# A change to a kernel

A Trainium2 kernel in raw Bass. Each change is traced through the code before it is run; then its result is given, and at the end why.

## The inputs

From the reference program:

~~~python
kernel_name = 'mk_xattn_ffn_d1_seqx_r4_b0bbc6'
~~~

The reference program's inputs, by name, type and shape:

~~~text
x: float32 [16, 128, 1024]
ctx_4096: float32 [16, 128, 1024]
L0_xattn_Wq: float32 [128, 128]
L0_xattn_bq: float32 [128]
L0_xattn_Wk: float32 [128, 128]
L0_xattn_bk: float32 [128]
L0_xattn_Wv: float32 [128, 128]
L0_xattn_bv: float32 [128]
L0_xattn_Wo: float32 [128, 128]
L0_xattn_bo: float32 [128]
L0_ffn_w1: int32 [22016, 64]
L0_ffn_s1: float32 [44032]
L0_ffn_w2: int32 [22016, 64]
L0_ffn_s2: float32 [44032]
L0_ffn_w3: int32 [22016, 64]
L0_ffn_s3: float32 [44032]
~~~

## The kernel

This version passes the check below. Parts that the changes do not touch are left out, as marked.

~~~python
import concourse.bass as bass
from concourse import mybir
from contextlib import ExitStack
def kernel_body(nc, x, ctx_in, wq, bq, wk, bk, wv, bv, wo, bo, w1, s1, w2, s2, w3, s3, out):
    fp32, fp16, i32 = mybir.dt.float32, mybir.dt.float16, mybir.dt.int32
    ALU, ACT, AX = mybir.AluOpType, mybir.ActivationFunctionType, mybir.AxisListType
    B, D, L = x.shape
    P = 128
    H = 8
    LH = L // H
    HH = H // 2
    HL = HH * LH
    G = 64
    F = w1.shape[0] * 2 * G // L
    NT = -(-F // P)
    LAST = F - (NT - 1) * P
    K = L // P
    T = B * D
    TW = 512
    TS = T // TW
    TOK = TW // P
    YG = TOK * L // 512
    GT = TS * YG
    ROWG = F // G
    MB = L // (2 * P)
    EPS = 1e-5
    SCALE = float(LH) ** -0.5
    XS = 10
    WS = 11
    HSH = 13
    TINY = 2.0 ** -40
    LAG = YG + 2
    with ExitStack() as stack:
        def sb(name, shape, dt):
            return stack.enter_context(nc.sbuf_tensor(name, shape, dt))
        def sem(name):
            return stack.enter_context(nc.semaphore(name))
# ... lines 38 to 43 left out
        q_int = sb("q_int", [P, 2, L], i32)
        w_nat16 = sb("w_nat16", [P, 2, 2, L], fp16)
        s1_sb = sb("s1_sb", [P, NT - 1, 2 * K], fp32)
        s3_sb = sb("s3_sb", [P, NT - 1, 2 * K], fp32)
        s31_sb = sb("s31_sb", [P, 2 * K], fp32)
        s2_sb = sb("s2_sb", [P, 2 * MB, ROWG + 1], fp32)
        ident = sb("ident", [P, P], fp32)
        ident16 = sb("ident16", [P, P], fp16)
        wT = sb("wT", [P, 4, P], fp32)
        bq_row = sb("bq_row", [P, P], fp32)
        bk_row = sb("bk_row", [P, P], fp32)
        bv_col = sb("bv_col", [P, 1], fp32)
        bo_col = sb("bo_col", [P, 1], fp32)
        neg_half = sb("neg_half", [P, 1], fp32)
        smax = sb("smax", [P, 3], fp32)
        smax31 = sb("smax31", [P, 1], fp32)
        smax_all = sb("smax_all", [P, 3], fp32)
        pow2 = sb("pow2", [P, 3], fp32)
        winv = sb("winv", [P, 3], fp32)
        prod = sb("prod", [P, 1], fp32)
        a_scale = sb("a_scale", [P, 1], fp32)
        h_scale = sb("h_scale", [P, 1], fp32)
        y_scale = sb("y_scale", [P, 1], fp32)
# ... lines 67 to 84 left out
        ctx = [part(0, 1), part(1, 1)]
        vbuf = [part(2, 1), part(3, 1)]
        xn, qT, kT, prob, wop, x2 = (part(n, 1) for n in range(4, 10))
        w_nat = part(9, 1)
# ... lines 89 to 99 left out
        bank = [stack.enter_context(nc.psum_tensor(f"bank{n}", [P, 512], fp32)) for n in range(8)]
        q_ps, k_ps, v_ps, s_ps = bank[0:2], bank[2:4], bank[4:6], bank[6:8]
        wop_ps, y_ps, t_ps = bank[0:2], bank[2:4], bank[4:6]
        a_ps, b_ps, o_ps, end_ps = [bank[0], bank[2]], [bank[1], bank[3]], bank[4:6], bank[6:8]
        s_scales = sem("s_scales")
        s_proj_in = sem("s_proj_in")
        s_bias_in = sem("s_bias_in")
# ... lines 107 to 109 left out
        s_bias = sem("s_bias")
        s_smax = sem("s_smax")
        s_smax31 = sem("s_smax31")
        s_smax_all = sem("s_smax_all")
        s_pow = sem("s_pow")
        s_sc = sem("s_sc")
# ... lines 116 to 120 left out
        s_q, s_k, s_v = sem("s_q"), sem("s_k"), sem("s_v")
# ... lines 122 to 145 left out
        def after(eng, s, count):
            if not (type(count) is int and count <= 0):
                eng.wait_ge(s, count)
        def num(at):
            return 2 * at[0] + at[1]
        def nxt(at):
            return (at[0], 1) if at[1] == 0 else (at[0] + 1, 0)
        def prv(at):
            return (at[0], 0) if at[1] == 1 else (at[0] - 1, 1)
        END = ((NT - 1) // 2, 1)
        def is_end(at):
            return type(at[0]) is int and at == END
        def mat(at, m):
            if is_end(at) and m == 2:
                return 3 * NT - 2, 0, (3 * NT - 2) // 2
            return 3 * num(at) + m, (3 * at[1] + m) % 2, 3 * at[0] + (3 * at[1] + m) // 2
# ... lines 162 to 166 left out
        def _(sp):
            def load_batch(at):
                b = num(at)
                after(sp, s_mv1, b - 1)
                sp.dma_start(acc[:, bass.ds(b, 1), :], x[bass.ds(b, 1)].rearrange("b s l -> s b l")).then_inc(x_in[at[1]], 16)
                after(sp, s_v, 2 * (b - 1))
                sp.dma_start(ctx[at[1]], ctx_in[bass.ds(b, 1)].rearrange("b s l -> s (b l)")).then_inc(c_in[at[1]], 16)
            def load_weights(at, m):
                n, slot, _ = mat(at, m)
                i = num(at)
                dst = raw[:, slot, :]
                after(sp, s_unp, n - 1)
                if m < 2:
                    src = w1_rows if m == 0 else w3_rows
                    d = dst[:, 0:K * G].rearrange("p (c j) -> p c j", c=K)
                    half = K // 2
                    if is_end(at):
                        for rows, w in ((d[0:LAST], w3_rows), (d[LAST:P], w1_rows)):
                            sp.dma_start(rows, w[i * P:F]).then_inc(raw_in[slot], 16)
                    else:
                        for c in (0, half):
                            sp.dma_start(d[:, c:c + half, :], src[bass.ds(i * P, P), c:c + half, :]).then_inc(raw_in[slot], 16)
                else:
                    d = dst.rearrange("p (m r j) -> p m r j", m=MB, r=3)
                    first = ROWG // 2 + i
                    sp.dma_start(d[:, :, 0:1, :], w2_rows[:, :, bass.ds(i, 1), :]).then_inc(raw_in[slot], 16)
                    if is_end(at):
                        sp.dma_start(d[:, :, 1:2, :], w2_rows[:, :, first:first + 1, :]).then_inc(raw_in[slot], 16)
                    else:
                        sp.dma_start(d[:, :, 1:3, :], w2_rows[:, :, bass.ds(first, 2), :]).then_inc(raw_in[slot], 16)
            load_batch((0, 0))
            load_batch((0, 1))
            load_weights((0, 0), 0)
            load_weights((0, 0), 1)
            with sp.Fori(1, B // 2) as u:
                load_batch((u, 0))
                load_batch((u, 1))
            load_weights((0, 0), 2)
            with sp.Fori(0, (NT - 2) // 2) as u:
                for at in ((u, 1), (u + 1, 0)):
                    for m in range(3):
                        load_weights(at, m)
            load_weights(END, 0)
            load_weights(END, 2)
            with sp.Fori(0, B) as b:
                sp.wait_ge(s_acc_end, 2 * (b + 1))
                sp.dma_start(out[bass.ds(b, 1)].rearrange("b s l -> s b l"), acc[:, bass.ds(b, 1), :]).then_inc(s_out, 16)
            sp.wait_ge(s_out, 16 * B)
        @block.gpsimd
        def _(pool):
# ... lines 217 to 223 left out
            def gate():
                nc.gpsimd.tensor_tensor(gate_pool[:, :], neg_half[:, :], neg_half[:, :], ALU.add)
# ... lines 226 to 231 left out
            def rstd_1(at):
                rstd(num(at), s_ln1, ln1, s_rstd1, rstd1, s_nb1, nb1, s_xn)
            def rstd_2(at):
                rstd(num(at), s_ln2, ln2, s_rstd2, rstd2, s_nb2, nb2, s_x2)
            def scale_prob(at):
                b = num(at)
                for hf in range(2):
                    pool.wait_ge(s_rinv, 2 * b + hf + 1)
                    p = prob[:, hf * HL:(hf + 1) * HL].rearrange("p (h e) -> p h e", h=HH)
                    r = rinv[:, hf * HH:(hf + 1) * HH].unsqueeze(2).to_broadcast([P, HH, LH])
                    nc.gpsimd.tensor_tensor(p, p, r, ALU.mult).then_inc(s_prob, 1)
            def att_step(at, first=False, ahead=True):
                if not first:
                    rstd_2(prv(at))
                scale_prob(at)
                if ahead:
                    rstd_1(nxt(nxt(at)))
            def split(at, m):
                n, slot, _ = mat(at, m)
                f = q_int[:, slot, :].bitcast(fp32)
                pool.wait_ge(s_wf, n + 1)
                before, tile = ((m + 1) % 3, num(at) + m // 2) if not is_end(at) or m < 2 else (2, num(at))
                after(pool, w_in[before], 16 * tile)
                gate()
                nc.gpsimd.tensor_scalar(w_nat16[:, slot, 0, :], f, 1.0, 1.0, ALU.mult, ALU.mult).then_inc(s_whi, 1)
                pool.wait_ge(s_whi, n + 1)
                nc.gpsimd.tensor_tensor(w_nat16[:, slot, 1, :], f, w_nat16[:, slot, 0, :], ALU.subtract).then_inc(s_wlo, 1)
            def h_low(at, t):
                n = TS * num(at) + t
                o = t * TW
                pool.wait_ge(s_hhi, n + 1)
                nc.gpsimd.tensor_tensor(h_lo[at[1]][:, o:o + TW], h32[t % 2], h_hi[at[1]][:, o:o + TW],
                                        ALU.subtract).then_inc(s_hlo, 1)
            def ffn_step(at):
                for t in range(TS):
                    if t < 3 and not (t == 1 and is_end(nxt(at))):
                        split(nxt(at), t)
                    h_low(at, t)
            rstd_1((0, 0))
            rstd_1((0, 1))
            att_step((0, 0), first=True)
            pool.wait_ge(s_smax, 5)
            nc.gpsimd.partition_all_reduce(smax_all[:, :], smax[:, :], P, bass.bass_isa.ReduceOp.max).then_inc(s_smax_all, 1)
            att_step((0, 1))
            split((0, 0), 0)
            split((0, 0), 1)
            with pool.Fori(1, B // 2 - 1) as u:
                att_step((u, 0))
                att_step((u, 1))
            last = B // 2 - 1
# ... lines 282 to 298 left out
        def _(act):
# ... lines 300 to 337 left out
            def att_step(at, first=False, last=False, ahead=True):
                exps(at)
                if not first:
                    norm_2(prv(at))
                if not last:
                    copy_v(nxt(at))
                if not first:
                    x_high(prv(at))
                copy_wop(at)
                if ahead:
                    norm_1(nxt(nxt(at)))
            def weight_slot(at, m):
                n, slot, _ = mat(at, m)
                i = num(at)
                if m < 2:
                    after(act, s_ab, TS * (i - 1))
                    dst = w13[at[1]][:, 2 * m * L:2 * (m + 1) * L]
                else:
                    after(act, s_y, GT * (i - 1))
                    dst = w2T[at[1]]
                act.wait_ge(s_wlo, n + 1)
                nc.scalar.sem_inc(s_turn, 1)
                act.dma_start(dst.rearrange("p (c r) -> p c r", r=P), w_nat16[:, slot, :, :].rearrange("p h l -> p (h l)"),
                              transpose=True).then_inc(w_in[m], 16)
# ... lines 362 to 370 left out
            def h_high(at, t):
                rows = slice(0, LAST if is_end(at) else P)
                act.wait_ge(s_h, TS * num(at) + t + 1)
                after(act, s_y, GT * (num(at) - 1))
                nc.scalar.activation(h_hi[at[1]][rows, t * TW:(t + 1) * TW], h32[t % 2][rows], ACT.Copy).then_inc(s_hhi, 1)
            def ffn_step(at):
                for t in range(TS):
                    silu(at, t)
                    if t == 0:
                        weight_slot(at, 2)
                    elif t < 3 and not is_end(at) and not (t == 2 and is_end(nxt(at))):
                        weight_slot(nxt(at), t - 1)
                    h_high(at, t)
            with nc.allow_non_contiguous_dma(reason="biases and scales, once"):
                for n, w in enumerate((wq, wk, wv, wo)):
                    act.dma_start(w_nat[:, n * P:(n + 1) * P], w).then_inc(s_proj_in, 16)
                act.dma_start(bq_row[:, :], bq.rearrange("(a o) -> a o", a=1).to_broadcast([P, P])).then_inc(s_bias_in, 16)
                act.dma_start(bk_row[:, :], bk.rearrange("(a o) -> a o", a=1).to_broadcast([P, P])).then_inc(s_bias_in, 16)
                act.dma_start(bv_col[:, :], bv.rearrange("(o a) -> o a", a=1)).then_inc(s_bias_in, 16)
                act.dma_start(bo_col[:, :], bo.rearrange("(o a) -> o a", a=1)).then_inc(s_bias_in, 16)
                full = (NT - 1) * P
                for s, s_sb, half in ((s1, s1_sb, slice(LAST, P)), (s3, s3_sb, slice(0, LAST))):
                    rows = s.rearrange("(h g) -> h g", g=2 * K)
                    act.dma_start(s_sb[:, :, :], rows[0:full].rearrange("(i p) g -> p i g", p=P)).then_inc(s_scales, 16)
                    act.dma_start(s31_sb[half, :], rows[full:F]).then_inc(s_scales, 16)
                pairs = s2.rearrange("(m p r k) -> m p r k", p=P, r=2, k=ROWG)
                for m in range(MB):
                    act.dma_start(s2_sb[:, 2 * m:2 * m + 2, 0:ROWG], pairs[m]).then_inc(s_scales, 16)
            act.wait_ge(s_projT, 4)
            for n in range(4):
                nc.scalar.activation(wT[:, n, :], bank[6][:, n * P:(n + 1) * P], ACT.Copy).then_inc(s_proj, 1)
            act.wait_ge(s_bias_in, 16 * 4)
            norm_1((0, 0))
            copy_v((0, 0))
# ... lines 405 to 440 left out
        def _(pe):
            def cols(n, w=P):
                return slice(n * w, (n + 1) * w)
            def project(at):
                b = num(at)
                pe.wait_ge(c_in[at[1]], 16 * (at[0] + 1))
                for hf in range(2):
                    after(pe, s_res, 2 * (b - 2) + hf + 1)
                    for h in range(HH):
                        mm = nc.tensor.matmul(k_ps[hf][:, cols(h)], ctx[at[1]][:, cols(hf * HH + h)], wT[:, 1, :], start=True, stop=True)
                    mm.then_inc(s_k, 1)
                for hf in range(2):
                    after(pe, s_ve, 2 * (b - 1) + hf + 1)
                    after(pe, s_xlo, 2 * (b - 3) + hf + 1)
                    nc.tensor.matmul(v_ps[hf][:, :], wT[:, 2, :], ctx[at[1]][:, cols(hf, HL)], start=True, stop=True).then_inc(s_v, 1)
                pe.wait_ge(s_xn, b + 1)
                for hf in range(2):
                    after(pe, s_wope, 2 * (b - 2) + hf + 1)
                    for h in range(HH):
                        mm = nc.tensor.matmul(q_ps[hf][:, cols(h)], xn[:, cols(hf * HH + h)], wT[:, 0, :], start=True, stop=True)
                    mm.then_inc(s_q, 1)
            def scores(at):
                b = num(at)
                for hf in range(2):
                    pe.wait_ge(s_qe, 2 * b + hf + 1)
                    pe.wait_ge(s_ke, 2 * b + hf + 1)
                    after(pe, s_exp, H * (b - 1) + HH * (hf + 1))
                    for h in range(HH):
                        c = cols(hf * HH + h)
                        mm = nc.tensor.matmul(s_ps[hf][:, cols(h)], qT[:, c], kT[:, c], start=True, stop=True)
                    mm.then_inc(s_score, 1)
            def turn_x(at, v_next):
                b = num(at)
# ... lines 474 to 502 left out
            def att_step(at, first=False):
                scores(at)
                project(nxt(at))
                if not first:
                    turn_x(prv(at), v_next=True)
                wo_prob(at, last=False)
                attend(at, last=False)
# ... lines 510 to 525 left out
            def down(at, t, g):
                n = GT * num(at) + YG * t + g
                if t == 0 and g == 0:
                    pe.wait_ge(w_in[2], 16 * (num(at) + 1))
                if g == 0:
                    pe.wait_ge(s_hlo, TS * num(at) + t + 1)
                after(pe, s_acc, n if t == g == 0 else n - 1)
                tok, odd = cols(t * TOK + g // 2), g % 2
                dst = o_ps[g % 2][:, :].rearrange("p (m c) -> p m c", m=MB)
                hi, lo = h_hi[at[1]], h_lo[at[1]]
                nc.tensor.matmul(dst, hi[:, tok], w2_at(at[1], 0, odd), start=True, stop=False)
                nc.tensor.matmul(dst, hi[:, tok], w2_at(at[1], 1, odd), start=False, stop=False)
                nc.tensor.matmul(dst, lo[:, tok], w2_at(at[1], 0, odd), start=False, stop=True).then_inc(s_y, 1)
            def gate_up_end(t, k):
                if t == 0 and k == 0:
                    pe.wait_ge(w_in[0], 16 * NT)
                if k == 0:
                    pe.wait_ge(s_h, TS * (NT - 1) + t - 1)
                tok = slice(t * TW, (t + 1) * TW)
                hi, lo = w13_at(1, 0, 0)[:, cols(k)], w13_at(1, 0, 1)[:, cols(k)]
                dst = a_ps[t % 2][:, :]
                nc.tensor.matmul(dst, hi, xT_hi[:, k, tok], start=(k == 0), stop=False)
                nc.tensor.matmul(dst, hi, xT_lo[:, k, tok], start=False, stop=False)
                mm = nc.tensor.matmul(dst, lo, xT_hi[:, k, tok], start=False, stop=(k == K - 1))
                if k == K - 1:
                    mm.then_inc(s_ab, 1)
            def down_end(n):
                if n == 0:
                    pe.wait_ge(w_in[2], 16 * NT)
                if n % YG == 0:
                    pe.wait_ge(s_hlo, TS * (NT - 1) + n // YG + 1)
                after(pe, s_acc_end, n - 1)
                tok, odd = cols(n // 2), n % 2
                dst = end_ps[n % 2][:, :].rearrange("p (m c) -> p m c", m=MB)
                nc.tensor.matmul(dst, h_hi[1][:, tok], w2_at(1, 0, odd), start=True, stop=False)
                nc.tensor.matmul(dst, h_hi[1][0:LAST, tok], w2_at(1, 1, odd)[0:LAST], start=False, stop=True).then_inc(s_y_end, 1)
            def ffn_step(at):
                for t in range(TS):
                    for piece in range(8):
                        gate_up(at, t, piece)
                        down(prv(at), t, piece)
            def gate_up_all(at, t):
                for piece in range(8):
                    gate_up(at, t, piece)
            pe.wait_ge(s_ident, 4)
            pe.wait_ge(s_proj_in, 16 * 4)
            for n in range(4):
                nc.tensor.transpose(bank[6][:, cols(n)], w_nat[:, cols(n)], ident[:, :]).then_inc(s_projT, 1)
            pe.wait_ge(s_proj, 4)
            project((0, 0))
# ... lines 576 to 597 left out
                ffn_step((u, 0))
                ffn_step((u, 1))
            ffn_step((NT // 2 - 1, 0))
            for n in range(GT + LAG):
                if n < GT:
                    gate_up_end(n // YG, n % YG)
                    down(prv(END), n // YG, n % YG)
                if n >= LAG:
                    down_end(n - LAG)
        @block.vector
        def _(dve):
            dve.wait_ge(s_bias_in, 16 * 4)
            nc.vector.tensor_scalar(bq_row[:, :], bq_row[:, :], SCALE, None, ALU.mult).then_inc(s_bias, 1)
            def gate():
                nc.vector.memset(gate_dve[:, :], 0.0)
            def stats(b, src, st, mv, ln, s_bn, s_mv, s_ln, scale):
                gate()
                for hf in range(2):
                    nc.vector.bn_stats(st[:, hf, :], src[:, hf * 512:(hf + 1) * 512]).then_inc(s_bn, 1)
                dve.wait_ge(s_bn, 2 * (b + 1))
                gate()
                nc.vector.bn_aggr(mv[:, :], st[:, :, :]).then_inc(s_mv, 1)
                dve.wait_ge(s_mv, b + 1)
                nc.vector.tensor_scalar(ln[:, 0:1], mv[:, 0:1], -1.0, None, ALU.mult).then_inc(s_ln, 1)
                nc.vector.tensor_scalar(ln[:, 1:2], mv[:, 1:2], EPS, scale, ALU.add, ALU.mult).then_inc(s_ln, 1)
            def x_row(b):
                return acc[:, bass.ds(b, 1), :].rearrange("p a l -> p (a l)")
            def stats_1(at):
                b = num(at)
                dve.wait_ge(x_in[at[1]], 16 * (at[0] + 1))
                after(dve, s_nb1, b)
                stats(b, x_row(b), stats1, mv1, ln1, s_bn1, s_mv1, s_ln1, 1.0)
            def stats_2(at):
                b = num(at)
                dve.wait_ge(s_res, 2 * (b + 1))
                after(dve, s_nb2, b)
                stats(b, x_row(b), stats2, mv2, ln2, s_bn2, s_mv2, s_ln2, 2.0 ** (-2 * XS))
            def copy_q(at, hf):
                b = num(at)
                dve.wait_ge(s_q, 2 * b + hf + 1)
                bias = bq_row[:, :].unsqueeze(1).to_broadcast([P, HH, P])
                nc.vector.scalar_tensor_tensor(out=qT[:, hf * HL:(hf + 1) * HL].rearrange("p (h o) -> p h o", h=HH),
                                               in0=q_ps[hf][:, :].rearrange("p (h o) -> p h o", h=HH), scalar=SCALE,
                                               in1=bias, op0=ALU.mult, op1=ALU.add).then_inc(s_qe, 1)
            def copy_k(at, hf):
                b = num(at)
                dve.wait_ge(s_k, 2 * b + hf + 1)
                bias = bk_row[:, :].unsqueeze(1).to_broadcast([P, HH, P])
                nc.vector.tensor_tensor(kT[:, hf * HL:(hf + 1) * HL].rearrange("p (h o) -> p h o", h=HH),
                                        k_ps[hf][:, :].rearrange("p (h o) -> p h o", h=HH), bias, ALU.add).then_inc(s_ke, 1)
            def maxes(at):
                b = num(at)
                for hf in range(2):
                    dve.wait_ge(s_score, 2 * b + hf + 1)
                    after(dve, s_exp, H * b)
                    nc.vector.tensor_reduce(nmax[:, hf * HH:(hf + 1) * HH], s_ps[hf][:, :].rearrange("p (h e) -> p h e", h=HH),
                                            AX.X, ALU.max, negate=True).then_inc(s_nmax, 1)
            def invert(at, hf):
                b = num(at)
                dve.wait_ge(s_exp, H * b + HH * (hf + 1))
                after(dve, s_prob, 2 * b)
                nc.vector.reciprocal(rinv[:, hf * HH:(hf + 1) * HH], rsum[:, hf * HH:(hf + 1) * HH]).then_inc(s_rinv, 1)
            def residual(at, ps=y_ps):
                b = num(at)
                for hf in range(2):
                    dve.wait_ge(s_att, 2 * b + hf + 1)
                    after(dve, s_xn, b + 1)
                    xs = x_row(b)[:, hf * HL:(hf + 1) * HL]
                    nc.vector.scalar_tensor_tensor(out=xs, in0=ps[hf][:, :], scalar=bo_col[:, 0:1], in1=xs,
                                                   op0=ALU.add, op1=ALU.add).then_inc(s_res, 1)
            def x_low(at):
                b = num(at)
                for hf in range(2):
                    dve.wait_ge(s_xhi, 2 * b + hf + 1)
                    ks = slice(hf * K // 2, (hf + 1) * K // 2)
                    nc.vector.tensor_tensor(xT_lo[:, ks, bass.ds(b * D, D)], t_ps[hf][:, :].rearrange("p (k s) -> p k s", s=D),
                                            xT_hi[:, ks, bass.ds(b * D, D)], ALU.subtract).then_inc(s_xlo, 1)
            def att_step(at, first=False, ahead=True):
                maxes(at)
                if not first:
                    stats_2(prv(at))
                for hf in range(2):
                    invert(at, hf)
                    copy_k(nxt(at), hf)
                if ahead:
                    stats_1(nxt(nxt(at)))
                for hf in range(2):
                    copy_q(nxt(at), hf)
                if not first:
                    x_low(prv(at))
                residual(at)
            def unpack(at, m):
                n, slot, nth = mat(at, m)
                i = num(at)
                dve.wait_ge(raw_in[slot], 32 * (nth + 1))
                after(dve, s_wlo, n - 1)
                if m < 2:
                    src = raw[:, slot, 0:K * G].rearrange("p (c j) -> p c j", c=K)
                    dst = q_int[:, slot, :].rearrange("p (c e j) -> p c e j", c=K, e=2)
                    high, low, high_src, low_src = dst[:, :, 0, :], dst[:, :, 1, :], src, src
                elif is_end(at):
                    src = raw[:, slot, :].rearrange("p (m r j) -> p m r j", m=MB, r=3)
                    dst = q_int[:, slot, :].rearrange("p (m e j) -> p m e j", m=MB, e=4)
                    high, high_src = dst[:, :, 0:2, :], src[:, :, 0:1, :].to_broadcast([P, MB, 2, G])
                    low, low_src = dst[:, :, 2:4, :], src[:, :, 1:2, :].to_broadcast([P, MB, 2, G])
                else:
                    src = raw[:, slot, :].rearrange("p (m r j) -> p m r j", m=MB, r=3)
                    dst = q_int[:, slot, :].rearrange("p (m e j) -> p m e j", m=MB, e=4)
                    high, high_src = dst[:, :, 0:4:3, :], src[:, :, 0:3:2, :]
                    low, low_src = dst[:, :, 1:3, :], src[:, :, 0:2, :]
                nc.vector.tensor_scalar(high, high_src, 4, None, ALU.arith_shift_right)
                nc.vector.tensor_scalar(low, low_src, 28, 28, ALU.logical_shift_left, ALU.arith_shift_right).then_inc(s_unp, 1)
                f = q_int[:, slot, :].bitcast(fp32)
                if m < 2:
                    q = q_int[:, slot, :].rearrange("p (g j) -> p g j", j=G)
                    w = f.rearrange("p (g j) -> p g j", j=G)
                    s = s31_sb[:, :] if is_end(at) else (s1_sb, s3_sb)[m][:, bass.ds(i, 1), :].rearrange("p a g -> p (a g)")
                    s = s.unsqueeze(2).to_broadcast([P, 2 * K, G])
                else:
                    q = q_int[:, slot, :].rearrange("p (r g j) -> p r g j", r=2 * MB, j=G)
                    w = f.rearrange("p (r g j) -> p r g j", r=2 * MB, j=G)
                    s = s2_sb[:, :, bass.ds(2 * i, 2)].unsqueeze(3).to_broadcast([P, 2 * MB, 2, G])
                dve.wait_ge(s_unp, n + 1)
                nc.vector.tensor_tensor(w, q, s, ALU.mult).then_inc(s_wf, 1)
            def make_h(at, t):
                n = TS * num(at) + t
                dve.wait_ge(s_silu, n + 1)
                after(dve, s_hlo, n - 1)
                nc.vector.scalar_tensor_tensor(out=h32[t % 2], in0=b_ps[t % 2][:, :], scalar=h_scale[:, 0:1],
                                               in1=silu_sb[t % 2], op0=ALU.mult, op1=ALU.mult).then_inc(s_h, 1)
            def add_y(at, t, g):
                n = GT * num(at) + YG * t + g
                dve.wait_ge(s_y, n + 1)
                a = acc[:, t * TOK + g // 2, :].rearrange("p (m c r) -> p r m c", m=MB, r=2)[:, g % 2]
                y = o_ps[g % 2][:, :].rearrange("p (m c) -> p m c", m=MB)
                nc.vector.scalar_tensor_tensor(out=a, in0=y, scalar=y_scale[:, 0:1], in1=a,
                                               op0=ALU.mult, op1=ALU.add).then_inc(s_acc, 1)
            def make_h_end(t):
                n = TS * (NT - 1) + t
                dve.wait_ge(s_silu, n + 1)
                dve.wait_ge(s_hlo, n - 1)
                nc.vector.scalar_tensor_tensor(out=h32[t % 2][0:LAST], in0=a_ps[t % 2][0:LAST, :], scalar=h_scale[0:LAST, 0:1],
                                               in1=silu_sb[t % 2][0:LAST], op0=ALU.mult, op1=ALU.mult).then_inc(s_h, 1)
            def h_low_end(t):
                tok = slice(t * TW, (t + 1) * TW)
                dve.wait_ge(s_hhi, TS * (NT - 1) + t + 1)
                nc.vector.tensor_tensor(h_hi[1][LAST:P, tok], h32[t % 2][0:LAST], h_hi[1][0:LAST, tok],
                                        ALU.subtract).then_inc(s_hlo, 1)
            def add_y_end(n):
                dve.wait_ge(s_y_end, n + 1)
                a = acc[:, n // 2, :].rearrange("p (m c r) -> p r m c", m=MB, r=2)[:, n % 2]
                y = end_ps[n % 2][:, :].rearrange("p (m c) -> p m c", m=MB)
                nc.vector.scalar_tensor_tensor(out=a, in0=y, scalar=y_scale[:, 0:1], in1=a,
                                               op0=ALU.mult, op1=ALU.add).then_inc(s_acc_end, 1)
            def ffn_step(at):
                for t in range(TS):
                    if t < 3 and not (t == 1 and is_end(nxt(at))):
                        unpack(nxt(at), t)
                    for g in range(YG):
                        add_y(prv(at), t, g)
                    make_h(at, t)
            stats_1((0, 0))
            for hf in range(2):
                copy_k((0, 0), hf)
            for hf in range(2):
                copy_q((0, 0), hf)
            stats_1((0, 1))
            att_step((0, 0), first=True)
            dve.wait_ge(s_scales, 16 * (4 + MB))
            for n, s_sb in enumerate((s1_sb[:, :, :], s3_sb[:, :, :], s2_sb[:, :, 0:ROWG])):
                nc.vector.tensor_reduce(smax[:, n:n + 1], s_sb, AX.XY, ALU.max, apply_absolute_value=True).then_inc(s_smax, 1)
            nc.vector.tensor_reduce(smax31[:, :], s31_sb[:, :], AX.X, ALU.max, apply_absolute_value=True).then_inc(s_smax31, 1)
            dve.wait_ge(s_smax31, 1)
            dve.wait_ge(s_smax, 3)
            for n, rows in ((0, slice(LAST, P)), (1, slice(0, LAST))):
                nc.vector.tensor_tensor(smax[rows, n:n + 1], smax[rows, n:n + 1], smax31[rows, :], ALU.max).then_inc(s_smax, 1)
            att_step((0, 1))
            dve.wait_ge(s_smax_all, 1)
            nc.vector.tensor_scalar(smax_all[:, :], smax_all[:, :], TINY, None, ALU.max).then_inc(s_pow, 1)
            dve.wait_ge(s_pow, 1)
            nc.vector.tensor_scalar(pow2[:, :].bitcast(i32), smax_all[:, :].bitcast(i32), 0x7F800000, None,
                                    ALU.bitwise_and).then_inc(s_pow, 1)
            dve.wait_ge(s_pow, 2)
            nc.vector.reciprocal(winv[:, :], pow2[:, :]).then_inc(s_pow, 1)
            dve.wait_ge(s_pow, 3)
            nc.vector.tensor_scalar(a_scale[:, :], pow2[:, 0:1], 2.0 ** -(XS + WS), None, ALU.mult).then_inc(s_pow, 1)
            nc.vector.tensor_scalar(h_scale[:, :], winv[:, 0:1], 2.0 ** -(XS + WS + HSH), None, ALU.mult).then_inc(s_pow, 1)
            nc.vector.tensor_scalar(prod[:, :], pow2[:, 0:1], pow2[:, 1:2], 2.0 ** (HSH - WS), ALU.mult, ALU.mult).then_inc(s_pow, 1)
            dve.wait_ge(s_pow, 6)
            nc.vector.tensor_scalar(y_scale[:, :], prod[:, :], pow2[:, 2:3], None, ALU.mult).then_inc(s_pow, 1)
            nc.vector.tensor_scalar(winv[:, :], winv[:, :], 2.0 ** WS, None, ALU.mult).then_inc(s_pow, 1)
            dve.wait_ge(s_pow, 8)
            every = slice(0, P)
            for s_sb, rows, n in ((s1_sb[:, :, :], every, 0), (s3_sb[:, :, :], every, 1), (s2_sb[:, :, 0:ROWG], every, 2),
                                  (s31_sb[0:LAST, :], slice(0, LAST), 1), (s31_sb[LAST:P, :], slice(LAST, P), 0)):
                nc.vector.tensor_scalar(s_sb, s_sb, winv[rows, n:n + 1], None, ALU.mult).then_inc(s_sc, 1)
            dve.wait_ge(s_sc, 5)
            nc.vector.tensor_copy(s2_sb[:, :, ROWG:ROWG + 1], s2_sb[:, :, ROWG - 1:ROWG]).then_inc(s_sc, 1)
            unpack((0, 0), 0)
            unpack((0, 0), 1)
            with dve.Fori(1, B // 2 - 1) as u:
                att_step((u, 0))
                att_step((u, 1))
            last = B // 2 - 1
            att_step((last, 0), ahead=False)
            maxes((last, 1))
            stats_2((last, 0))
            invert((last, 1), 0)
            invert((last, 1), 1)
            dve.wait_ge(s_sc, 6)
            unpack((0, 0), 2)
            x_low((last, 0))
            residual((last, 1), ps=bank[6:8])
            stats_2((last, 1))
            make_h((0, 0), 0)
            make_h((0, 0), 1)
            x_low((last, 1))
            unpack((0, 1), 0)
            make_h((0, 0), 2)
            unpack((0, 1), 1)
            make_h((0, 0), 3)
            unpack((0, 1), 2)
            ffn_step((0, 1))
            with dve.Fori(1, NT // 2 - 1) as u:
                ffn_step((u, 0))
                ffn_step((u, 1))
            ffn_step((NT // 2 - 1, 0))
            for n in range(GT + LAG):
                if n < GT:
                    add_y(prv(END), n // YG, n % YG)
                if n % YG == 0 and 0 < n <= GT:
                    h_low_end(n // YG - 1)
                if n >= LAG:
                    add_y_end(n - LAG)
                if n % YG == YG - 1 and n < GT:
                    make_h_end(n // YG)
_INS = ['x', 'ctx_4096', 'L0_xattn_Wq', 'L0_xattn_bq', 'L0_xattn_Wk', 'L0_xattn_bk', 'L0_xattn_Wv', 'L0_xattn_bv',
        'L0_xattn_Wo', 'L0_xattn_bo', 'L0_ffn_w1', 'L0_ffn_s1', 'L0_ffn_w2', 'L0_ffn_s2', 'L0_ffn_w3', 'L0_ffn_s3']
def kernel(**inputs):
    import numpy as _np
    import concourse.bacc as _bacc
    from concourse import mybir as _mybir
    from concourse.bass_utils import run_bass_kernel_spmd as _run
    nc = _bacc.Bacc("TRN2", target_bir_lowering=False, num_devices=1)
    arrays, args = {}, []
    for name in _INS:
        a = _np.ascontiguousarray(inputs[name])
        arrays[f"in_{name}_dram"] = a
        args.append(nc.dram_tensor(f"in_{name}_dram", a.shape, _mybir.dt.from_np(a.dtype), kind="ExternalInput").ap())
    shape = inputs['x'].shape
    args.append(nc.dram_tensor("out_0_dram", shape, _mybir.dt.float32, kind="ExternalOutput").ap())
    kernel_body(nc, *args)
    r = _run(nc, [arrays], core_ids=[0])
    return r.results[0]["out_0_dram"]
~~~

## The check

Each version is built for the chip and then run in the instruction-level simulator with its race detector on. The run must end, and the outputs must be finite and agree with the reference within bounds. A version can fail by a data race, a semaphore race, a deadlock, NaN or inf, wrong values, a read of memory that it has not written, or a refusal by the build. The simulator fills memory that was never written with NaN and refuses most reads of bytes that still belong to an earlier tile.

## Change 1, to the kernel above

~~~diff
--- before.py
+++ after.py
@@ -29,7 +29,8 @@
     WS = 11
     HSH = 13
     TINY = 2.0 ** -40
-    LAG = YG + 2
+    LAG = YG + 1
+    WARM = 48
     with ExitStack() as stack:
         def sb(name, shape, dt):
             return stack.enter_context(nc.sbuf_tensor(name, shape, dt))
@@ -153,6 +154,10 @@
         def prv(at):
             return (at[0], 0) if at[1] == 1 else (at[0] - 1, 1)
         END = ((NT - 1) // 2, 1)
+        def ups(n):
+            return min(GT, n * 4 // 3)
+        def ends(n):
+            return max(0, (n - LAG) * 4 // 3)
         def is_end(at):
             return type(at[0]) is int and at == END
         def mat(at, m):
@@ -195,7 +200,20 @@
                     else:
                         sp.dma_start(d[:, :, 1:3, :], w2_rows[:, :, bass.ds(first, 2), :]).then_inc(raw_in[slot], 16)
             load_batch((0, 0))
-            load_batch((0, 1))
+            with nc.allow_non_contiguous_dma(reason="biases and scales, once"):
+                for row, b in ((bk_row, bk), (bq_row, bq)):
+                    sp.dma_start(row[:, :], b.rearrange("(a o) -> a o", a=1).to_broadcast([P, P])).then_inc(s_bias_in, 16)
+                for col, b in ((bv_col, bv), (bo_col, bo)):
+                    sp.dma_start(col[:, :], b.rearrange("(o a) -> o a", a=1)).then_inc(s_bias_in, 16)
+                load_batch((0, 1))
+                full = (NT - 1) * P
+                for s, s_sb, half in ((s1, s1_sb, slice(LAST, P)), (s3, s3_sb, slice(0, LAST))):
+                    rows = s.rearrange("(h g) -> h g", g=2 * K)
+                    sp.dma_start(s_sb[:, :, :], rows[0:full].rearrange("(i p) g -> p i g", p=P)).then_inc(s_scales, 16)
+                    sp.dma_start(s31_sb[half, :], rows[full:F]).then_inc(s_scales, 16)
+                pairs = s2.rearrange("(m p r k) -> m p r k", p=P, r=2, k=ROWG)
+                for m in range(MB):
+                    sp.dma_start(s2_sb[:, 2 * m:2 * m + 2, 0:ROWG], pairs[m]).then_inc(s_scales, 16)
             load_weights((0, 0), 0)
             load_weights((0, 0), 1)
             with sp.Fori(1, B // 2) as u:
@@ -246,6 +264,14 @@
                 scale_prob(at)
                 if ahead:
                     rstd_1(nxt(nxt(at)))
+            def normalise_scales():
+                pool.wait_ge(s_pow, 8)
+                every = slice(0, P)
+                for s_sb, rows, n in ((s1_sb[:, :, :], every, 0), (s3_sb[:, :, :], every, 1), (s2_sb[:, :, 0:ROWG], every, 2),
+                                      (s31_sb[0:LAST, :], slice(0, LAST), 1), (s31_sb[LAST:P, :], slice(LAST, P), 0)):
+                    nc.gpsimd.tensor_scalar(s_sb, s_sb, winv[rows, n:n + 1], 1.0, ALU.mult, ALU.mult).then_inc(s_sc, 1)
+                pool.wait_ge(s_sc, 5)
+                nc.gpsimd.tensor_scalar(s2_sb[:, :, ROWG:ROWG + 1], s2_sb[:, :, ROWG - 1:ROWG], 1.0, 1.0, ALU.mult, ALU.mult).then_inc(s_sc, 1)
             def split(at, m):
                 n, slot, _ = mat(at, m)
                 f = q_int[:, slot, :].bitcast(fp32)
@@ -273,9 +299,14 @@
             pool.wait_ge(s_smax, 5)
             nc.gpsimd.partition_all_reduce(smax_all[:, :], smax[:, :], P, bass.bass_isa.ReduceOp.max).then_inc(s_smax_all, 1)
             att_step((0, 1))
+            att_step((1, 0))
+            normalise_scales()
+            att_step((1, 1))
+            att_step((2, 0))
             split((0, 0), 0)
+            att_step((2, 1))
             split((0, 0), 1)
-            with pool.Fori(1, B // 2 - 1) as u:
+            with pool.Fori(3, B // 2 - 1) as u:
                 att_step((u, 0))
                 att_step((u, 1))
             last = B // 2 - 1
@@ -381,21 +412,8 @@
                     elif t < 3 and not is_end(at) and not (t == 2 and is_end(nxt(at))):
                         weight_slot(nxt(at), t - 1)
                     h_high(at, t)
-            with nc.allow_non_contiguous_dma(reason="biases and scales, once"):
-                for n, w in enumerate((wq, wk, wv, wo)):
-                    act.dma_start(w_nat[:, n * P:(n + 1) * P], w).then_inc(s_proj_in, 16)
-                act.dma_start(bq_row[:, :], bq.rearrange("(a o) -> a o", a=1).to_broadcast([P, P])).then_inc(s_bias_in, 16)
-                act.dma_start(bk_row[:, :], bk.rearrange("(a o) -> a o", a=1).to_broadcast([P, P])).then_inc(s_bias_in, 16)
-                act.dma_start(bv_col[:, :], bv.rearrange("(o a) -> o a", a=1)).then_inc(s_bias_in, 16)
-                act.dma_start(bo_col[:, :], bo.rearrange("(o a) -> o a", a=1)).then_inc(s_bias_in, 16)
-                full = (NT - 1) * P
-                for s, s_sb, half in ((s1, s1_sb, slice(LAST, P)), (s3, s3_sb, slice(0, LAST))):
-                    rows = s.rearrange("(h g) -> h g", g=2 * K)
-                    act.dma_start(s_sb[:, :, :], rows[0:full].rearrange("(i p) g -> p i g", p=P)).then_inc(s_scales, 16)
-                    act.dma_start(s31_sb[half, :], rows[full:F]).then_inc(s_scales, 16)
-                pairs = s2.rearrange("(m p r k) -> m p r k", p=P, r=2, k=ROWG)
-                for m in range(MB):
-                    act.dma_start(s2_sb[:, 2 * m:2 * m + 2, 0:ROWG], pairs[m]).then_inc(s_scales, 16)
+            for n, w in enumerate((wk, wv, wq, wo)):
+                act.dma_start(w_nat[:, n * P:(n + 1) * P], w).then_inc(s_proj_in, 16)
             act.wait_ge(s_projT, 4)
             for n in range(4):
                 nc.scalar.activation(wT[:, n, :], bank[6][:, n * P:(n + 1) * P], ACT.Copy).then_inc(s_proj, 1)
@@ -447,17 +465,17 @@
                 for hf in range(2):
                     after(pe, s_res, 2 * (b - 2) + hf + 1)
                     for h in range(HH):
-                        mm = nc.tensor.matmul(k_ps[hf][:, cols(h)], ctx[at[1]][:, cols(hf * HH + h)], wT[:, 1, :], start=True, stop=True)
+                        mm = nc.tensor.matmul(k_ps[hf][:, cols(h)], ctx[at[1]][:, cols(hf * HH + h)], wT[:, 0, :], start=True, stop=True)
                     mm.then_inc(s_k, 1)
                 for hf in range(2):
                     after(pe, s_ve, 2 * (b - 1) + hf + 1)
                     after(pe, s_xlo, 2 * (b - 3) + hf + 1)
-                    nc.tensor.matmul(v_ps[hf][:, :], wT[:, 2, :], ctx[at[1]][:, cols(hf, HL)], start=True, stop=True).then_inc(s_v, 1)
+                    nc.tensor.matmul(v_ps[hf][:, :], wT[:, 1, :], ctx[at[1]][:, cols(hf, HL)], start=True, stop=True).then_inc(s_v, 1)
                 pe.wait_ge(s_xn, b + 1)
                 for hf in range(2):
                     after(pe, s_wope, 2 * (b - 2) + hf + 1)
                     for h in range(HH):
-                        mm = nc.tensor.matmul(q_ps[hf][:, cols(h)], xn[:, cols(hf * HH + h)], wT[:, 0, :], start=True, stop=True)
+                        mm = nc.tensor.matmul(q_ps[hf][:, cols(h)], xn[:, cols(hf * HH + h)], wT[:, 2, :], start=True, stop=True)
                     mm.then_inc(s_q, 1)
             def scores(at):
                 b = num(at)
@@ -568,6 +586,8 @@
                 for piece in range(8):
                     gate_up(at, t, piece)
             pe.wait_ge(s_ident, 4)
+            for n in range(WARM):
+                nc.tensor.matmul(bank[7][:, cols(n % 4)], ident16[:, :], ident16[:, :], start=True, stop=True)
             pe.wait_ge(s_proj_in, 16 * 4)
             for n in range(4):
                 nc.tensor.transpose(bank[6][:, cols(n)], w_nat[:, cols(n)], ident[:, :]).then_inc(s_projT, 1)
@@ -598,16 +618,15 @@
                 ffn_step((u, 0))
                 ffn_step((u, 1))
             ffn_step((NT // 2 - 1, 0))
-            for n in range(GT + LAG):
+            for n in range(GT + 1):
+                for piece in range(ups(n), ups(n + 1)):
+                    gate_up_end(piece // YG, piece % YG)
                 if n < GT:
-                    gate_up_end(n // YG, n % YG)
                     down(prv(END), n // YG, n % YG)
-                if n >= LAG:
-                    down_end(n - LAG)
+                for group in range(ends(n), ends(n + 1)):
+                    down_end(group)
         @block.vector
         def _(dve):
-            dve.wait_ge(s_bias_in, 16 * 4)
-            nc.vector.tensor_scalar(bq_row[:, :], bq_row[:, :], SCALE, None, ALU.mult).then_inc(s_bias, 1)
             def gate():
                 nc.vector.memset(gate_dve[:, :], 0.0)
             def stats(b, src, st, mv, ln, s_bn, s_mv, s_ln, scale):
@@ -672,7 +691,7 @@
                     ks = slice(hf * K // 2, (hf + 1) * K // 2)
                     nc.vector.tensor_tensor(xT_lo[:, ks, bass.ds(b * D, D)], t_ps[hf][:, :].rearrange("p (k s) -> p k s", s=D),
                                             xT_hi[:, ks, bass.ds(b * D, D)], ALU.subtract).then_inc(s_xlo, 1)
-            def att_step(at, first=False, ahead=True):
+            def att_step(at, first=False, ahead=True, between=None):
                 maxes(at)
                 if not first:
                     stats_2(prv(at))
@@ -685,6 +704,8 @@
                     copy_q(nxt(at), hf)
                 if not first:
                     x_low(prv(at))
+                if between:
+                    between()
                 residual(at)
             def unpack(at, m):
                 n, slot, nth = mat(at, m)
@@ -707,18 +728,23 @@
                     low, low_src = dst[:, :, 1:3, :], src[:, :, 0:2, :]
                 nc.vector.tensor_scalar(high, high_src, 4, None, ALU.arith_shift_right)
                 nc.vector.tensor_scalar(low, low_src, 28, 28, ALU.logical_shift_left, ALU.arith_shift_right).then_inc(s_unp, 1)
-                f = q_int[:, slot, :].bitcast(fp32)
-                if m < 2:
-                    q = q_int[:, slot, :].rearrange("p (g j) -> p g j", j=G)
-                    w = f.rearrange("p (g j) -> p g j", j=G)
-                    s = s31_sb[:, :] if is_end(at) else (s1_sb, s3_sb)[m][:, bass.ds(i, 1), :].rearrange("p a g -> p (a g)")
-                    s = s.unsqueeze(2).to_broadcast([P, 2 * K, G])
+            def scale_weights(at, m):
+                n, slot, _ = mat(at, m)
+                i = num(at)
+                view = "p (r g j) -> p r g j"
+                r = 1 if m < 2 else 2 * MB
+                q = q_int[:, slot, :].rearrange(view, r=r, j=G)
+                w = q_int[:, slot, :].bitcast(fp32).rearrange(view, r=r, j=G)
+                if m == 2:
+                    s = s2_sb[:, :, bass.ds(2 * i, 2)]
                 else:
-                    q = q_int[:, slot, :].rearrange("p (r g j) -> p r g j", r=2 * MB, j=G)
-                    w = f.rearrange("p (r g j) -> p r g j", r=2 * MB, j=G)
-                    s = s2_sb[:, :, bass.ds(2 * i, 2)].unsqueeze(3).to_broadcast([P, 2 * MB, 2, G])
+                    s = s31_sb[:, :].unsqueeze(1) if is_end(at) else (s1_sb, s3_sb)[m][:, bass.ds(i, 1), :]
+                s = s.unsqueeze(3).to_broadcast([P, r, q.shape[2], G])
                 dve.wait_ge(s_unp, n + 1)
                 nc.vector.tensor_tensor(w, q, s, ALU.mult).then_inc(s_wf, 1)
+            def weights(at, m):
+                unpack(at, m)
+                scale_weights(at, m)
             def make_h(at, t):
                 n = TS * num(at) + t
                 dve.wait_ge(s_silu, n + 1)
@@ -752,50 +778,55 @@
             def ffn_step(at):
                 for t in range(TS):
                     if t < 3 and not (t == 1 and is_end(nxt(at))):
-                        unpack(nxt(at), t)
+                        weights(nxt(at), t)
                     for g in range(YG):
                         add_y(prv(at), t, g)
                     make_h(at, t)
+            def largest_scales():
+                dve.wait_ge(s_scales, 16 * (4 + MB))
+                for n, s_sb in enumerate((s1_sb[:, :, :], s3_sb[:, :, :])):
+                    nc.vector.tensor_reduce(smax[:, n:n + 1], s_sb, AX.XY, ALU.max, apply_absolute_value=True).then_inc(s_smax, 1)
+            def largest_scales_2():
+                nc.vector.tensor_reduce(smax[:, 2:3], s2_sb[:, :, 0:ROWG], AX.XY, ALU.max, apply_absolute_value=True).then_inc(s_smax, 1)
+                nc.vector.tensor_reduce(smax31[:, :], s31_sb[:, :], AX.X, ALU.max, apply_absolute_value=True).then_inc(s_smax31, 1)
+                dve.wait_ge(s_smax31, 1)
+                dve.wait_ge(s_smax, 3)
+                for n, rows in ((0, slice(LAST, P)), (1, slice(0, LAST))):
+                    nc.vector.tensor_tensor(smax[rows, n:n + 1], smax[rows, n:n + 1], smax31[rows, :], ALU.max).then_inc(s_smax, 1)
+            def powers():
+                dve.wait_ge(s_smax_all, 1)
+                nc.vector.tensor_scalar(smax_all[:, :], smax_all[:, :], TINY, None, ALU.max).then_inc(s_pow, 1)
+                dve.wait_ge(s_pow, 1)
+                nc.vector.tensor_scalar(pow2[:, :].bitcast(i32), smax_all[:, :].bitcast(i32), 0x7F800000, None,
+                                        ALU.bitwise_and).then_inc(s_pow, 1)
+                dve.wait_ge(s_pow, 2)
+                nc.vector.reciprocal(winv[:, :], pow2[:, :]).then_inc(s_pow, 1)
+                dve.wait_ge(s_pow, 3)
+                nc.vector.tensor_scalar(a_scale[:, :], pow2[:, 0:1], 2.0 ** -(XS + WS), None, ALU.mult).then_inc(s_pow, 1)
+                nc.vector.tensor_scalar(h_scale[:, :], winv[:, 0:1], 2.0 ** -(XS + WS + HSH), None, ALU.mult).then_inc(s_pow, 1)
+                nc.vector.tensor_scalar(prod[:, :], pow2[:, 0:1], pow2[:, 1:2], 2.0 ** (HSH - WS), ALU.mult, ALU.mult).then_inc(s_pow, 1)
+                dve.wait_ge(s_pow, 6)
+                nc.vector.tensor_scalar(y_scale[:, :], prod[:, :], pow2[:, 2:3], None, ALU.mult).then_inc(s_pow, 1)
+                nc.vector.tensor_scalar(winv[:, :], winv[:, :], 2.0 ** WS, None, ALU.mult).then_inc(s_pow, 1)
+            def scale_first():
+                dve.wait_ge(s_sc, 6)
+                scale_weights((0, 0), 0)
             stats_1((0, 0))
+            dve.wait_ge(s_bias_in, 16 * 4)
+            nc.vector.tensor_scalar(bq_row[:, :], bq_row[:, :], SCALE, None, ALU.mult).then_inc(s_bias, 1)
             for hf in range(2):
                 copy_k((0, 0), hf)
+            stats_1((0, 1))
+            dve.wait_ge(s_bias, 1)
             for hf in range(2):
                 copy_q((0, 0), hf)
-            stats_1((0, 1))
-            att_step((0, 0), first=True)
-            dve.wait_ge(s_scales, 16 * (4 + MB))
-            for n, s_sb in enumerate((s1_sb[:, :, :], s3_sb[:, :, :], s2_sb[:, :, 0:ROWG])):
-                nc.vector.tensor_reduce(smax[:, n:n + 1], s_sb, AX.XY, ALU.max, apply_absolute_value=True).then_inc(s_smax, 1)
-            nc.vector.tensor_reduce(smax31[:, :], s31_sb[:, :], AX.X, ALU.max, apply_absolute_value=True).then_inc(s_smax31, 1)
-            dve.wait_ge(s_smax31, 1)
-            dve.wait_ge(s_smax, 3)
-            for n, rows in ((0, slice(LAST, P)), (1, slice(0, LAST))):
-                nc.vector.tensor_tensor(smax[rows, n:n + 1], smax[rows, n:n + 1], smax31[rows, :], ALU.max).then_inc(s_smax, 1)
-            att_step((0, 1))
-            dve.wait_ge(s_smax_all, 1)
-            nc.vector.tensor_scalar(smax_all[:, :], smax_all[:, :], TINY, None, ALU.max).then_inc(s_pow, 1)
-            dve.wait_ge(s_pow, 1)
-            nc.vector.tensor_scalar(pow2[:, :].bitcast(i32), smax_all[:, :].bitcast(i32), 0x7F800000, None,
-                                    ALU.bitwise_and).then_inc(s_pow, 1)
-            dve.wait_ge(s_pow, 2)
-            nc.vector.reciprocal(winv[:, :], pow2[:, :]).then_inc(s_pow, 1)
-            dve.wait_ge(s_pow, 3)
-            nc.vector.tensor_scalar(a_scale[:, :], pow2[:, 0:1], 2.0 ** -(XS + WS), None, ALU.mult).then_inc(s_pow, 1)
-            nc.vector.tensor_scalar(h_scale[:, :], winv[:, 0:1], 2.0 ** -(XS + WS + HSH), None, ALU.mult).then_inc(s_pow, 1)
-            nc.vector.tensor_scalar(prod[:, :], pow2[:, 0:1], pow2[:, 1:2], 2.0 ** (HSH - WS), ALU.mult, ALU.mult).then_inc(s_pow, 1)
-            dve.wait_ge(s_pow, 6)
-            nc.vector.tensor_scalar(y_scale[:, :], prod[:, :], pow2[:, 2:3], None, ALU.mult).then_inc(s_pow, 1)
-            nc.vector.tensor_scalar(winv[:, :], winv[:, :], 2.0 ** WS, None, ALU.mult).then_inc(s_pow, 1)
-            dve.wait_ge(s_pow, 8)
-            every = slice(0, P)
-            for s_sb, rows, n in ((s1_sb[:, :, :], every, 0), (s3_sb[:, :, :], every, 1), (s2_sb[:, :, 0:ROWG], every, 2),
-                                  (s31_sb[0:LAST, :], slice(0, LAST), 1), (s31_sb[LAST:P, :], slice(LAST, P), 0)):
-                nc.vector.tensor_scalar(s_sb, s_sb, winv[rows, n:n + 1], None, ALU.mult).then_inc(s_sc, 1)
-            dve.wait_ge(s_sc, 5)
-            nc.vector.tensor_copy(s2_sb[:, :, ROWG:ROWG + 1], s2_sb[:, :, ROWG - 1:ROWG]).then_inc(s_sc, 1)
-            unpack((0, 0), 0)
-            unpack((0, 0), 1)
-            with dve.Fori(1, B // 2 - 1) as u:
+            att_step((0, 0), first=True, between=largest_scales)
+            att_step((0, 1), between=largest_scales_2)
+            att_step((1, 0), between=powers)
+            att_step((1, 1), between=lambda: unpack((0, 0), 0))
+            att_step((2, 0), between=scale_first)
+            att_step((2, 1), between=lambda: weights((0, 0), 1))
+            with dve.Fori(3, B // 2 - 1) as u:
                 att_step((u, 0))
                 att_step((u, 1))
             last = B // 2 - 1
@@ -804,33 +835,32 @@
             stats_2((last, 0))
             invert((last, 1), 0)
             invert((last, 1), 1)
-            dve.wait_ge(s_sc, 6)
-            unpack((0, 0), 2)
+            weights((0, 0), 2)
             x_low((last, 0))
             residual((last, 1), ps=bank[6:8])
             stats_2((last, 1))
             make_h((0, 0), 0)
             make_h((0, 0), 1)
             x_low((last, 1))
-            unpack((0, 1), 0)
+            weights((0, 1), 0)
             make_h((0, 0), 2)
-            unpack((0, 1), 1)
+            weights((0, 1), 1)
             make_h((0, 0), 3)
-            unpack((0, 1), 2)
+            weights((0, 1), 2)
             ffn_step((0, 1))
             with dve.Fori(1, NT // 2 - 1) as u:
                 ffn_step((u, 0))
                 ffn_step((u, 1))
             ffn_step((NT // 2 - 1, 0))
-            for n in range(GT + LAG):
+            for n in range(GT + 1):
                 if n < GT:
                     add_y(prv(END), n // YG, n % YG)
-                if n % YG == 0 and 0 < n <= GT:
-                    h_low_end(n // YG - 1)
-                if n >= LAG:
-                    add_y_end(n - LAG)
-                if n % YG == YG - 1 and n < GT:
-                    make_h_end(n // YG)
+                if n > 0 and ups(n) // YG > ups(n - 1) // YG:
+                    h_low_end(ups(n) // YG - 1)
+                for group in range(ends(n), ends(n + 1)):
+                    add_y_end(group)
+                if ups(n + 1) // YG > ups(n) // YG:
+                    make_h_end(ups(n) // YG)
 _INS = ['x', 'ctx_4096', 'L0_xattn_Wq', 'L0_xattn_bq', 'L0_xattn_Wk', 'L0_xattn_bk', 'L0_xattn_Wv', 'L0_xattn_bv',
         'L0_xattn_Wo', 'L0_xattn_bo', 'L0_ffn_w1', 'L0_ffn_s1', 'L0_ffn_w2', 'L0_ffn_s2', 'L0_ffn_w3', 'L0_ffn_s3']
 def kernel(**inputs):
~~~

### Trace

1. The diff, hunk by hunk.
- Constants: `LAG` becomes YG + 1, and `WARM = 48` is new.
- Helpers `ups` and `ends` are new. They set the end-phase schedule.
- sync queue: bias and scale loads move here (`bk_row`, `bq_row`, `bv_col`, `bo_col`, `s1_sb`, `s3_sb`, `s31_sb`, `s2_sb`; `s_bias_in`, `s_scales`).
- gpsimd: `normalise_scales` is new (`s_pow`, `s_sc`). Steps (1,0) to (2,1) are peeled, and the loop starts at 3.
- scalar queue: only the four weight loads remain, in the order wk, wv, wq, wo.
- tensor: `wT` indices are 0, 1, 2 for k, v, q. 48 warm matmuls go to bank 7. The end loop is new.
- vector: the bias product moves, `att_step` gains `between`, and `unpack` is split. The scale work becomes callbacks: `largest_scales`, `largest_scales_2`, `powers`, `scale_first`. The loop starts at 3, and the end loop is new.

2. Sizes. Two 512-column statistics give L = 1024. The four `make_h` calls give TS = 4, so T = 2048. With D = 128, B = 16. YG = 8, GT = 32, K = 8, MB = 4. F = 2752 gives NT = 22, which is even, and LAST = 64; the end tile places LAST rows beside P - LAST rows.

3. Biases and scales. `s_bias_in` receives four increments of 16, matching `16 * 4`. `s_scales` receives 4 + MB increments of 16, matching its wait. `load_batch((0, 0))` and `load_batch((0, 1))` on the sync queue wait on no positive count, so the sync queue reaches all of them. `bq_row` is read by `copy_q` only after `dve.wait_ge(s_bias, 1)`, and `bk_row` only after the `s_bias_in` wait. Count and order agree.

4. Weight order. `w_nat` blocks 0 to 3 hold wk, wv, wq, wo. `project` uses `wT[:, 0, :]` for k, `wT[:, 1, :]` for v and `wT[:, 2, :]` for q. The wo block keeps index 3; its reader `wo_prob` is left out.

5. Warm matmuls. They read fp16 `ident16` and write [128, 128] fp32 blocks of bank 7 with `start=True`. Bank 7 is next written by `scores`, on the same engine. The Trainium skill's TensorE page says matmuls start and complete in program order, so the `s_score` increment covers the earlier writes. The writer of `ident16` is left out. The printed guard is `pe.wait_ge(s_ident, 4)`, and whether it covers `ident16` is not visible.

6. Does the vector queue stall at the reordered start? `stats_1((0, 1))` has b = 1 and waits for `s_nb1` ≥ 1. That comes from gpsimd's `rstd_1((0, 0))`, which needs only `stats_1((0, 0))`. `copy_q((0, 0), hf)` then needs `s_q`, hence `s_xn` ≥ 1. Nothing in that chain needs a later vector instruction.

7. Vector step (0,0), with `between=largest_scales`. `first=True` skips `stats_2` and `x_low`. The callback waits for `s_scales` and adds 2 to `s_smax`. `residual((0,0))` follows and brings `s_res` to 2. On gpsimd, `att_step((0, 0), first=True)` does `scale_prob((0,0))`, giving `s_prob` = 2, and `rstd_1((1,0))`. Both have what they need.

8. The next gpsimd instruction is `pool.wait_ge(s_smax, 5)`, then `partition_all_reduce`, then `att_step((0, 1))`. Who supplies counts 3, 4 and 5? `largest_scales` gave 2. The reduce of `s2_sb` gives the third and the two `tensor_tensor` maxima give the fourth and fifth. All three are in `largest_scales_2`, the `between` of the vector engine's `att_step((0, 1), ...)`. Before the change all five increments came before vector's `att_step((0, 1))`.

9. Vector `att_step((0, 1))` up to its callback, with gpsimd held at that wait:
- `maxes((0,1))` needs `s_score` from the tensor queue, which is independent of gpsimd's next step.
- `stats_2((0,0))` needs `s_res` ≥ 2, and `s_nb2` ≥ 0 is no wait.
- `invert((0,1), hf)` needs `s_exp` and `s_prob` ≥ 2, which step 7 supplied.
- `copy_k((1,0), hf)` needs the tensor projection of b = 2.
- `stats_1((1,1))` has b = 3 and needs `s_nb1` ≥ 3, supplied by `rstd_1((1,0))`.
- `copy_q((1,0), hf)` needs `s_xn` ≥ 3, from `norm_1((1,0))` in scalar step (0,0).
- `x_low((0,0))` has `dve.wait_ge(s_xhi, 2 * b + hf + 1)`, so `s_xhi` ≥ 1.
- Only after that does `if between: between()` run.

10. Who raises `s_xhi` for b = 0? The name and the scalar step point to `x_high(prv(at))`. In scalar `att_step((0, 1))` the order is `exps((0,1))`, `norm_2((0,0))`, `copy_v((1,0))`, `x_high((0,0))`. So `x_high((0,0))` stands behind `norm_2((0,0))` on one queue, and the skill's PSUM page calls ScalarE's queue strict FIFO.

11. What does `norm_2((0,0))` need? It normalises with `rstd2` and `nb2`. The only call that makes them is gpsimd's `rstd_2(at)`, which passes `s_rstd2, rstd2, s_nb2, nb2`. For (0,0) that call is `rstd_2(prv(at))`, the first line of gpsimd's `att_step((0, 1))`, after the `s_smax` wait. The bodies of `norm` and `x_high` are left out, but a normalisation of b = 0 cannot correctly proceed before its reciprocal deviation exists. `rstd_2((0,0))` was not issued earlier: step (0,0) has `first=True` and issues no `rstd_2`, and each later step issues the one of `prv(at)`.

12. The cycle closes:
- gpsimd waits for `s_smax` ≥ 5 while it stands at 2, ahead of `rstd_2((0,0))`.
- Scalar waits in `norm_2((0,0))` for that result, ahead of `x_high((0,0))`.
- Vector waits in `x_low((0,0))` for `s_xhi` ≥ 1, ahead of `largest_scales_2`, the only source of the missing three counts.
No timing opens it, since each party is in program order. The semaphores never move again.

13. Does the later callback have the same shape? `powers` in (1,0) waits for `s_smax_all`, which gpsimd issues before its step (0,1), and `normalise_scales` follows gpsimd's step (1,0). `x_low((0,1))` before `powers` needs `rstd_2((0,1))`, at the head of gpsimd's step (1,0), ahead of `pool.wait_ge(s_pow, 8)`. That placement is sound; only the `s_smax` wait is on the wrong side of its `rstd_2`.

14. `scale_first` waits for `s_sc` ≥ 6 in step (2,0). gpsimd supplies it before its step (1,1), and the following `split((0, 0), 0)` stands after its step (2,0). The place where the scalar queue first calls `weight_slot((0, 0), 0)` is left out.

15. End phase. `ups` runs 0, 1, 2, 4, 5, 6, 8, reaches 16 at 12 and 32 at 24. `make_h_end` 0 to 3 come at n = 5, 11, 17, 23, and `h_low_end` 0 to 3 at 6, 12, 18, 24. `ends` is 0 at 9, 8 at 15, 16 at 21, 24 at 27 and 32 at 33, so all 32 groups run, each after its `h_low_end`. `gate_up_end(2, 0)` at n = 12 needs the `make_h_end(0)` of n = 5. At n = 11, `down_end(3)` needs `add_y_end(1)` of n = 10. The last accumulation, group 31 at n = 32, follows `add_y(31)` through the `s_acc_end` wait of `down_end(31)`, met by `add_y_end(29)` at n = 31. No stall or lost group shows there.

16. Weighing. The printed queue orders put the three missing `s_smax` counts behind a chain that needs the gpsimd work held by the `s_smax` wait. It is met in the second attention step, on every schedule, and precedes everything in the weight phase. The only unseen links are the waits inside `norm` and `x_high`, whose purpose the names and semaphores fix. The forecast is a deadlock among gpsimd, scalar and vector.

Verdict before the run: it deadlocks (chance of passing: 4 in 100).

### Result

The version deadlocked.

~~~text
DeadlockException: Deadlock detected!
simulate(): machine quiescent with 17 timeline(s) still parked — deadlock:
  core 0 I-114: parked on SemWait { wait: SyncWait { sync_type: semaphore, id: 130, ant_name: Some("s_v"), wait_mode: sem_ge_reg, wait_value: None, wait_reg: Some("SP_tmp_111") }, receive_overhead_ns: 0 }
  core 0 I-1407: parked on SemWait { wait: SyncWait { sync_type: semaphore, id: 125, ant_name: Some("s_x2"), wait_mode: sem_ge_imm, wait_value: Some(1), wait_reg: None }, receive_overhead_ns: 12 }
  core 0 I-266: parked on SemWait { wait: SyncWait { sync_type: semaphore, id: 107, ant_name: Some("s_smax"), wait_mode: sem_ge_imm, wait_value: Some(5), wait_reg: None }, receive_overhead_ns: 35 }
  core 0 I-3995: parked on SemWait { wait: SyncWait { sync_type: semaphore, id: 144, ant_name: Some("s_xhi"), wait_mode: sem_ge_imm, wait_value: Some(1), wait_reg: None }, receive_overhead_ns: 7 }
[cut]
~~~

## Trying a fix

Steps 8 to 12 found this fault. In the message, `s_smax` ≥ 5 is gpsimd's wait and `s_xhi` ≥ 1 vector's in `x_low((0, 0))`; `s_x2` ≥ 1 is likely tensor's. The list is cut. Gpsimd must run `att_step((0, 1))` before its reduction; `largest_scales_2` can stay.

~~~diff
--- before.py
+++ after.py
@@ -297,7 +297,7 @@
             rstd_1((0, 1))
             att_step((0, 0), first=True)
+            att_step((0, 1))
             pool.wait_ge(s_smax, 5)
             nc.gpsimd.partition_all_reduce(smax_all[:, :], smax[:, :], P, bass.bass_isa.ReduceOp.max).then_inc(s_smax_all, 1)
-            att_step((0, 1))
             att_step((1, 0))
             normalise_scales()
~~~

`rstd_2((0, 0))` now precedes the `s_smax` wait, so `x_low((0, 0))` can finish and `largest_scales_2` supply the last three counts. The reduction still precedes gpsimd's `att_step((1, 0))`, whose needs come from vector lines ahead of `powers`; `normalise_scales` follows. No count or buffer changes. The remaining risk is a second fault in the left-out scalar and tensor lines, in the warm matmuls' guard or in the new end schedule, none of which has run yet. Chance of passing: 85 in 100.

The patched version failed with a data race.

~~~text
RaceCondition: Serialization hazard (Pool instruction with Q7 core 4 reading SBUF partitions 64-79 then Pool instruction with Q7 core 0 reading SBUF partitions 64-79): the earlier instruction is Pool instruction #36 and engine Pool is only synchronized with Pool instructions through #32 when the current instruction issues; two Q7 cores both reading, or both writing, the same 16 SBUF partitions at the same time can corrupt data and hang the Pool engine (seen on trn2 hardware). Make the Pool engine wait for the earlier instruction's completion before it issues the current one.
Earlier instruction:
[cut]
~~~

### A second try, on top of the first

The first deadlock is gone, and a fault it hid now shows: the run reached a Pool race. The message, cut before it shows the instruction, says core 4 reads partitions 64-79 in Pool instruction #36, then core 0 does, with Pool synchronized only through #32. `normalise_scales`, which the change moved to gpsimd, scales `s1_sb`, `s3_sb` and `s2_sb` over all 128 partitions, then `s31_sb[0:LAST, :]`, then `s31_sb[LAST:P, :]`. Cores count from the operand's start, so with `LAST` = 64 the last one gives 64-79 to core 0; #36 is likely the `s2_sb` one. No wait separates them. The repair is to wait for `s_sc` ≥ 4, the four earlier increments, before that instruction. The following copy already waits for 5. No other printed Pool operand starts past partition 0.

~~~diff
--- before.py
+++ after.py
@@ -270,4 +270,6 @@
                 for s_sb, rows, n in ((s1_sb[:, :, :], every, 0), (s3_sb[:, :, :], every, 1), (s2_sb[:, :, 0:ROWG], every, 2),
                                       (s31_sb[0:LAST, :], slice(0, LAST), 1), (s31_sb[LAST:P, :], slice(LAST, P), 0)):
+                    if rows.start == LAST:
+                        pool.wait_ge(s_sc, 4)
                     nc.gpsimd.tensor_scalar(s_sb, s_sb, winv[rows, n:n + 1], 1.0, ALU.mult, ALU.mult).then_inc(s_sc, 1)
                 pool.wait_ge(s_sc, 5)
~~~

The wait stands before the fifth instruction alone, after exactly four increments, so it can be met and covers the whole-tensor readers and writers. The existing wait for 5 covers the shifted one before the whole-height copy. No semaphore total changes. The remaining risk lies behind this point: the left-out scalar and tensor orders in the weight phase, and the new end schedule, where counts for `s_acc_end` and `s_h` were traced but have not run. Chance of passing: 82 in 100.

The patched version passed the check.

The run confirms both moves together; the patched version was not run on a chip. The patch cures both faults and gives up the overlap of the last product with the ones before it. Issuing the shifted product first would still need a wait after it. In try 1, "The remaining risk is a second fault in the left-out scalar and tensor lines" proved false: it lay in printed `normalise_scales`. Also false there is "none of which has run yet": the warm matmuls precede `project((0, 0))`. That gpsimd "must run `att_step((0, 1))` before its reduction" is too strong: in the cycle traced, only `rstd_2((0, 0))` has to come before the `s_smax` wait.

## Why change 1 failed

The first rule comes from the code: a wait blocks everything after it on its engine's queue. Before the change, vector issued all five `s_smax` increments before its own `att_step((0, 1))`, so gpsimd's early wait was harmless. A chip would hang too (not run). The Trainium skill's page on debugging hangs names an unsatisfiable set of semaphore waits as a cause.

The second rule is that Pool program order does not hold the Q7 cores apart. The cores are counted from an operand's start partition, so a Pool instruction that starts elsewhere needs a wait or an explicit drain when one of its cores reads 16 partitions that another core may still be reading, or writes 16 partitions that another core may still be writing. A wait for three increments in that place would rest on the fourth product never finishing before the third. A wait for all four issued increments rests on no such order. Before the change the vector engine did these products, so no Q7 core took part.

The trace in hindsight. Steps 8 to 12 decided the deadlock and hold.

Steps 10 and 11 rested on the left-out `norm` and `x_high`. The parked waits, and the absence of the deadlock once the order was changed, bear that dependency out. The party list in step 12 omits the tensor queue, where the `s_x2` wait likely sits. For the same reason step 16 is likely wrong to call the waits inside `norm` and `x_high` the only unseen links: the body of the tensor queue's `turn_x` is left out too.

The doubts on `ident16` in step 5 and on the first `weight_slot` in step 14 come from unprinted lines; the patched version passed with both as they are. The trace named no second fault: it did not examine the order of the gpsimd products inside `normalise_scales`, where the race lay. The end schedule of step 15 ran in the patched version and passed.

To carry over. When a block of semaphore increments is moved into a callback inside a pipeline step, check each engine that waits on them: the work it issues after that wait must not be needed by anything standing before the callback on the producing queue. When work moves to gpsimd, also check the start partition of each operand, since program order alone does not keep two Q7 cores off the same partitions.
